# A change to a kernel

A Trainium2 kernel in raw Bass. Each change is traced through the code before it is run; then its result is given, and at the end why.

## The inputs

From the reference program:

~~~python
kernel_name = 'mk_decoder_preln_d4_seqx_r8_040d6f'
~~~

The reference program's inputs, by name, type and shape:

~~~text
x: float32 [8, 128, 128]
ctx_1024: float32 [8, 128, 128]
mask_BxS2_bf1: bool [8, 128]
L0_attn_ln_w: float32 [128]
L0_attn_ln_b: float32 [128]
L0_attn_W_in: float32 [128, 512]
L0_attn_conv_w: float32 [256, 1, 4]
L0_attn_conv_b: float32 [256]
L0_attn_W_xproj: float32 [256, 136]
L0_attn_W_dt: float32 [8, 256]
L0_attn_b_dt: float32 [256]
L0_attn_A_log: float32 [256, 64]
L0_attn_D: float32 [256]
L0_attn_W_out: float32 [256, 128]
L0_xattn_W_q: float32 [128, 128]
L0_xattn_W_kv: float32 [128, 256]
L0_xattn_W_c: float32 [128, 128]
L0_ffn_gate_weight: float32 [8, 128]
L0_ffn_w_gate: float32 [8, 64, 128]
L0_ffn_w_up: float32 [8, 64, 128]
L0_ffn_w_down: float32 [8, 128, 64]
L0_ffn_ws_gate: float32 [128, 128]
L0_ffn_ws_up: float32 [128, 128]
L0_ffn_ws_down: float32 [128, 128]
L1_attn_qkv_w: float32 [384, 128]
L1_attn_qkv_b: float32 [384]
L1_attn_proj_w: float32 [128, 128]
L1_attn_proj_b: float32 [128]
L1_attn_rel_pos_emb: float32 [255, 128]
L1_xattn_W: float32 [128, 256]
L1_xattn_b: float32 [128]
L1_ffn_Wg: float32 [128, 16]
L1_ffn_bg: float32 [16]
L1_ffn_bias: float32 [16]
L1_ffn_W1: float32 [16, 128, 256]
L1_ffn_b1: float32 [16, 256]
L1_ffn_W2: float32 [16, 256, 128]
L1_ffn_b2: float32 [16, 128]
L2_attn_wq: float32 [128, 128]
L2_attn_wk: float32 [128, 32]
L2_attn_wv: float32 [128, 32]
L2_attn_wo: float32 [128, 128]
L2_xattn_w_sim: float32 [384]
L2_xattn_b_sim: float32 [1]
L2_xattn_W_qv: float32 [512, 128]
L2_xattn_b_qv: float32 [128]
L2_ffn_ln1_w: float32 [128]
L2_ffn_ln1_b: float32 [128]
L2_ffn_ln2_w: float32 [128]
L2_ffn_ln2_b: float32 [128]
L2_ffn_Wqkv: float32 [128, 384]
L2_ffn_bqkv: float32 [384]
L2_ffn_Wo: float32 [128, 128]
L2_ffn_bo: float32 [128]
L2_ffn_gate_W: float32 [128, 8]
L2_ffn_fc1_w: float32 [8, 512, 128]
L2_ffn_fc1_b: float32 [8, 512]
L2_ffn_fc2_w: float32 [8, 128, 512]
L2_ffn_fc2_b: float32 [8, 128]
L3_attn_W_attn: float32 [128, 256]
L3_attn_b_attn: float32 [256]
L3_attn_W_k2: float32 [128, 128]
L3_attn_b_k2: float32 [128]
L3_attn_W_proj: float32 [128, 128]
L3_attn_b_proj: float32 [128]
L3_xattn_Wq: float32 [128, 128]
L3_xattn_bq: float32 [128]
L3_xattn_Wk: float32 [128, 128]
L3_xattn_bk: float32 [128]
L3_xattn_Wv: float32 [128, 128]
L3_xattn_bv: float32 [128]
L3_xattn_Wo: float32 [128, 128]
L3_xattn_bo: float32 [128]
L3_ffn_shared_up: float32 [512, 128]
L3_ffn_shared_gate: float32 [512, 128]
L3_ffn_shared_down: float32 [128, 512]
L3_ffn_routed_up: float32 [7, 512, 128]
L3_ffn_routed_gate: float32 [7, 512, 128]
L3_ffn_routed_down: float32 [7, 128, 512]
L3_ffn_router_w: float32 [7, 128]
~~~

## The kernel

This version passes the check below. Parts that the changes do not touch are left out, as marked.

~~~python
from contextlib import ExitStack
import numpy as np
import concourse.bass as bass
from concourse import mybir
F32 = mybir.dt.float32
BF16 = mybir.dt.bfloat16
U8 = mybir.dt.uint8
U32 = mybir.dt.uint32
ACT = mybir.ActivationFunctionType
ALU = mybir.AluOpType
AX = mybir.AxisListType
B, S, D = 8, 128, 128
T = B * S
HALF = 512
H, DH = 16, 8
HG = 4
NG = H // HG
# ... lines 18 to 20 left out
INNER, STATE, RANK, TAPS = 256, 64, 8, 4
IC = INNER // 128
FREQ = S // 2 + 1
class Steps:
    def __init__(self, sem):
        self.sem, self.n, self.i, self.k = sem, 0, None, 0
    def inc(self, instruction):
        instruction.then_inc(self.sem, 1)
        if self.i is None:
            self.n += 1
            return self.n
        self.k += 1
        return self.i * self.per + (self.n + self.k)
    def done(self, engine, instruction):
        engine.wait_ge(self.sem, self.inc(instruction))
# ... lines 36 to 42 left out
    def __init__(self, sem, depth, spare=0):
        self.sem, self.depth, self.spare = sem, depth, spare
        self.start = depth + spare
# ... lines 46 to 50 left out
    table, at = {}, 0
# ... lines 52 to 79 left out
ROWS_AT, ROWS_N = layout(ROWS)
# ... lines 81 to 84 left out
        def sb(name, shape, dt=F32):
            return ctx.enter_context(nc.sbuf_tensor(name, shape, dt))
        def sem(name):
            return ctx.enter_context(nc.semaphore(name))
        self.X = sb("X", [S, B, D])
        self.XN = sb("XN", [S, B, D])
        self.XNT = sb("XNT", [D, T])
# ... lines 92 to 110 left out
        self.pe_steps, self.act_steps = Steps(sem("pe_steps")), Steps(sem("act_steps"))
        self.dve_steps, self.pool_steps = Steps(sem("dve_steps")), Steps(sem("pool_steps"))
# ... lines 113 to 122 left out
        self.proj, self.evac = sem("proj"), sem("evac")
        self.n_proj = self.n_evac = self.n_values = 0
# ... lines 125 to 137 left out
        self.sem = sem
    def w(self, name, rows=slice(0, 128)):
        for table, pack in ((MAMBA_AT, self.mamba_pack), (SMALL_AT, self.small_pack)):
            if name in table:
                at, n = table[name]
                return pack[rows, at:at + n]
        raise KeyError(name)
    def row(self, name):
        at, n = ROWS_AT[name]
# ... lines 147 to 165 left out
        def _(pool):
            for ring in m.rings["pool"]:
                pool.sem_inc(ring.sem, ring.start)
            nc.gpsimd.memset(m.neghalf[:], -0.5)
        @block.tensor
        def _(pe):
            for ring in m.rings["tensor"]:
                pe.sem_inc(ring.sem, ring.start)
        @block.scalar
        def _(act):
            for ring in m.rings["scalar"]:
                act.sem_inc(ring.sem, ring.start)
# ... lines 178 to 183 left out
            nc.vector.tensor_copy(m.identb[:], m.w("ident"))
            nc.vector.tensor_tensor(m.select2[:], m.w("ident")[:, 0:STATE], m.w("ident")[:, STATE:], ALU.add)
def norm_stage(nc, m, src, dst, weight=None, bias=None):
    with ExitStack() as ctx:
        norm = Norm(nc, m, ctx, src, dst, weight, bias)
        norm.emit(ctx.enter_context(nc.Block()))
class Norm:
    def __init__(self, nc, m, ctx, src, dst, weight=None, bias=None):
        n = m.n_norm
        m.n_norm += 1
        self.nc, self.m, self.n, self.src, self.dst, self.weight, self.bias = nc, m, n, src, dst, weight, bias
        self.stats = ctx.enter_context(nc.sbuf_tensor(f"stats{n}", [S, B, 6], F32))
        self.mv = ctx.enter_context(nc.sbuf_tensor(f"mv{n}", [S, B, 2], F32))
        self.ve = ctx.enter_context(nc.sbuf_tensor(f"ve{n}", [S, B], F32))
        self.rstd = ctx.enter_context(nc.sbuf_tensor(f"rstd{n}", [S, B], F32))
        self.ps = ctx.enter_context(nc.psum_tensor(f"norm_ps{n}", [D, T], F32))
    def emit(self, block, ready=(None, None)):
        nc, m, n, src, dst, ps = self.nc, self.m, self.n, self.src, self.dst, self.ps
        stats, mv, ve, rstd, weight, bias = self.stats, self.mv, self.ve, self.rstd, self.weight, self.bias
        HB = B // 2
# ... lines 204 to 236 left out
        def _(pool):
            for half in range(2):
                bs = slice(half * HB, (half + 1) * HB)
                pool.wait_ge(m.stats_ready, 2 * n + half + 1)
                nc.gpsimd.tensor_tensor(rstd[:, bs], ve[:, bs], m.neghalf[:, bs], ALU.pow).then_inc(m.rstd_ready, 1)
        @block.tensor
        def _(pe):
            for b in range(B):
                pe.wait_ge(m.normed, n * B + b + 1)
                t = nc.tensor.transpose(ps[:, b * S:(b + 1) * S], dst[:, b, :], m.w("ident"))
                if b % 4 == 3:
                    t.then_inc(m.turned, 1)
        @block.scalar
        def _(act):
            act.wait_ge(m.turned, 2 * n + 2)
            copy_turned(nc.scalar, 1)
def project(nc, m, jobs):
    with ExitStack() as ctx:
        ps = [ctx.enter_context(nc.psum_tensor(f"proj_ps{m.n_proj}_{i}", [128, HALF], F32)) for i in range(4)]
        block = ctx.enter_context(nc.Block())
# ... lines 257 to 260 left out
        cols = lambda half: slice(half * HALF, (half + 1) * HALF)
# ... lines 262 to 290 left out
        ps = [[ctx.enter_context(nc.psum_tensor(f"in_ps{call}_{i}_{k}", [128, HALF], F32))
               for k in range(2 if turn else 1)] for i in range(slots)]
# ... lines 293 to 296 left out
        block = ctx.enter_context(nc.Block())
# ... lines 298 to 301 left out
        cols = lambda half: slice(half * HALF, (half + 1) * HALF)
# ... lines 303 to 363 left out
def attend(nc, m, QT, KT, V, O, bias=None, token_masks=None):
# ... lines 365 to 367 left out
    scale = float(DH) ** -0.5
    with ExitStack() as ctx:
        sb = lambda name, shape, dt=F32: ctx.enter_context(nc.sbuf_tensor(f"{name}_a{call}", shape, dt))
# ... lines 371 to 379 left out
        block = ctx.enter_context(nc.Block())
        ident = m.w("ident")
# ... lines 382 to 390 left out
        def _(pool):
            with pool.Fori(0, B // 2) as i:
                for lane in range(2):
                    pool.wait_ge(m.scored.sem, i * SC + (U0 + NG * lane + NG))
                    at = bass.ds(i * (2 * S) + lane * S, S)
# ... lines 396 to 402 left out
        def _(pe):
            def score(i, u):
# ... lines 405 to 410 left out
                if token_masks is not None:
                    qm, km = token_masks
                    at = bass.ds(i * (2 * S) + u // NG * S, S)
# ... lines 414 to 480 left out
        def _(act):
            def exp(i, u):
                n = i * SC + (U0 + u)
                act.wait_ge(m.shifted.sem, m.shifted.ended(n))
                nc.scalar.activation(shifted[u % 4][:], shifted[u % 4][:], ACT.Exp,
                                     scale=scale).then_inc(m.exped.sem, 1)
# ... lines 487 to 499 left out
def out_project(nc, m, O, weight, bias_row=None, bias_times=1.0, target=None, norm=None):
    Y = m.X if target is None else target
    n = m.n_tail
    m.n_tail += 1
    with ExitStack() as ctx:
        OT = ctx.enter_context(nc.sbuf_tensor(f"OT{n}", [D, T], F32))
        ps = ctx.enter_context(nc.psum_tensor(f"tail_t{n}", [D, T], F32))
        py = ctx.enter_context(nc.psum_tensor(f"tail_y{n}", [S, B, D], F32))
        norm = Norm(nc, m, ctx, *(norm or (m.X, m.XN)))
        block = ctx.enter_context(nc.Block())
        ready = []
# ... lines 511 to 513 left out
        halves = [slice(0, HALF), slice(HALF, T)]
        @block.tensor
        def _(pe):
            for b in range(B):
                t = nc.tensor.transpose(ps[:, b * S:(b + 1) * S], O[:, b, :], m.w("ident"))
                if b % 4 == 3:
                    t.then_inc(m.proj, 1)
            for b in range(B):
# ... lines 522 to 524 left out
                if b % 4 == 3:
                    t.then_inc(m.proj, 1)
        @block.scalar
        def _(act):
            for half in range(2):
                act.wait_ge(m.proj, base_p + half + 1)
                nc.scalar.activation(OT[:, halves[half]], ps[:, halves[half]], ACT.Copy).then_inc(m.evac, 1)
        @block.vector
        def _(dve):
            if bias_row is not None:
                m.dve_steps.done(dve, nc.vector.scalar_tensor_tensor(
                    out=Y[:], in0=bcast_mid(bias_row, B), scalar=bias_times, in1=Y[:], op0=ALU.mult, op1=ALU.add))
            for half in range(2):
                dve.wait_ge(m.proj, base_p + 3 + half)
                bs = slice(4 * half, 4 * half + 4)
                ready.append((m.dve_steps.sem, m.dve_steps.inc(
# ... lines 541 to 552 stand in the diff
                                                             "table_stored"))
        widened, cleared = m.sem("mask_widened"), m.sem("masks_cleared")
        tab = m.dram["rel_table"]
        @block.sync
        def _(sp):
            sp.wait_ge(copied, 1)
            sp.dma_start(tab, tableT[:]).then_inc(stored, 16)
            sp.wait_ge(stored, 16)
            sp.dma_start(m.pos_bias[:], bass.AP(tab.tensor, tab.offset, [[1, S], [2 * S, H], [1, S]])
                         ).then_inc(m.bias_loaded, 16)
        @block.vector
        def _(dve):
# ... lines 565 to 569 left out
            nc.vector.tensor_reduce(table[:], m.rel[:].rearrange("p c (h d) -> p c h d", h=H), AX.X,
                                    ALU.add).then_inc(summed, 1)
        @block.tensor
        def _(pe):
            pe.wait_ge(summed, 1)
# ... lines 575 to 584 stand in the diff
            act.wait_ge(widened, 1)
            nc.scalar.activation(m.q_mask[0:1, :], mask[0:1, :], ACT.Copy)
            nc.scalar.activation(m.k_mask[0:1, :], mask[0:1, :], ACT.Copy, scale=BIG)
        @block.gpsimd
        def _(pool):
            pool.wait_ge(widened, 1)
# ... lines 591 to 605 stand in the diff
        def _(pe):
            for b in range(B):
                for k, (source, w) in enumerate(terms):
                    t = nc.tensor.matmul(py[:, b, :], source(b), w, start=(k == 0), stop=(k == len(terms) - 1))
                if b % 4 == 3:
                    t.then_inc(m.proj, 1)
        @block.vector
        def _(dve):
# ... lines 614 to 617 left out
            for half in range(2):
                dve.wait_ge(m.proj, base + half + 1)
                bs = slice(4 * half, 4 * half + 4)
                ready.append((m.dve_steps.sem, m.dve_steps.inc(
# ... lines 622 to 624 left out
def mamba_stage(nc, m):
    norm_stage(nc, m, m.X, m.XN)
    norm_stage(nc, m, m.XN, m.O, m.w("ln_w"), m.w("ln_b"))
    with ExitStack() as outer:
        sb = lambda name, shape, dt=F32: outer.enter_context(nc.sbuf_tensor(name, shape, dt))
        u = sb("u", [128, IC, T])
        gate = sb("gate", [128, IC, T])
        delta = sb("delta", [128, IC, T])
        du = sb("du", [128, IC, T])
# ... lines 634 to 757 stand in the diff
    h = [[sb(f"h{c}{p}", [128, T]) for p in range(2)] for c in range(IC)]
    hC = [[sb(f"hC{c}{p}", [128, T]) for p in range(2)] for c in range(IC)]
    Cs = [sb(f"Cs{p}", [128, T]) for p in range(2)]
# ... lines 761 to 767 stand in the diff
    fed, scanned, weighed = Ring(m.sem("fed"), 4), Ring(m.sem("scanned"), 4), Ring(m.sem("c_weighed"), 4)
    first_summed, others_summed, summed1 = m.sem("first_summed"), m.sem("others_summed"), m.sem("summed1")
    halves = [slice(0, HALF), slice(HALF, T)]
    with nc.Block() as block:
        @block.gpsimd
        def _(pool):
            for ring in (weighed,):
                pool.sem_inc(ring.sem, ring.start)
            for c in range(IC):
# ... lines 777 to 783 stand in the diff
                pe.sem_inc(ring.sem, ring.start)
        @block.scalar
        def _(act):
            for ring in (c_copied, decayed):
                act.sem_inc(ring.sem, ring.start)
        @block.vector
        def _(dve):
            for ring in (fed, scanned):
                dve.sem_inc(ring.sem, ring.start)
            dve.sem_inc(first_summed, 1)
    with nc.Block() as block:
        @block.tensor
        def _(pe):
            def spread(out, n, c):
                for half in range(2):
                    for part, row in ((m.select2[:, bass.ds(n, 1)], BC[c]),
                                      (m.identb[:, bass.ds(n + c * STATE, 1)], BC[2])):
# ... lines 801 to 813 stand in the diff
                    if k != 2:
                        pe.wait_ge(weighed.sem, i * (2 * PASS) + (2 * k + 1))
                        add(0, p).then_inc(others_summed, 1)
                    pe.wait_ge(fed.sem, i * (2 * PASS) + (2 * k + 4))
                    spread(Bp, n, 0).then_inc(spread_b.sem, 1)
                    pe.wait_ge(c_copied.sem, n + 2)
                    spread(Cp, n, 1).then_inc(spread_c.sem, 1)
                    pe.wait_ge(weighed.sem, i * (2 * PASS) + (2 * k + 2))
                    add(1, p).then_inc(summed1, 1)
# ... lines 823 to 830 stand in the diff
                for k in range(PASS):
                    n, p = i * PASS + k, k % 2
                    for c in range(IC):
                        use = i * (2 * PASS) + (2 * k + c)
                        act.wait_ge(scanned.sem, scanned.free(use))
                        nc.scalar.activation(
                            decay[c][p][:, :, 1:S], delta[:, c, :].rearrange("p (b s) -> p b s", b=B)[:, :, 1:S],
                            ACT.Exp, scale=A[:, c, bass.ds(n, 1)]).then_inc(decayed.sem, 1)
                        if c == 0:
                            act.wait_ge(spread_c.sem, spread_c.ended(n))
                            act.wait_ge(weighed.sem, i * (2 * PASS) + (2 * k + 2))
                            nc.scalar.activation(Cs[p][:], Cp[:], ACT.Copy).then_inc(c_copied.sem, 1)
        @block.vector
        def _(dve):
            with dve.Fori(0, STATE // PASS) as i:
                for k in range(PASS):
                    n, p = i * PASS + k, k % 2
                    dve.wait_ge(spread_b.sem, spread_b.ended(n))
                    for c in range(IC):
                        use = i * (2 * PASS) + (2 * k + c)
                        dve.wait_ge(scanned.sem, scanned.ended(use) - 2)
                        nc.vector.tensor_tensor(inp[c][:], du[:, c, :], Bp[:], ALU.mult).then_inc(fed.sem, 1)
                    for c in range(IC):
                        use = i * (2 * PASS) + (2 * k + c)
# ... lines 855 to 858 left out
                            h[c][p][:], decay[c][p][:].rearrange("p b s -> p (b s)"), inp[c][:], 0.0,
                            ALU.mult, ALU.add).then_inc(scanned.sem, 1)
                    if k == 1:
# ... lines 862 to 871 stand in the diff
                for k in range(PASS):
                    n, p = i * PASS + k, k % 2
                    pool.wait_ge(c_copied.sem, c_copied.ended(n))
                    for c in range(IC):
                        use = i * (2 * PASS) + (2 * k + c)
                        pool.wait_ge(scanned.sem, scanned.ended(use))
                        if c == 1:
                            pool.wait_ge(summed1, n + 1)
                        elif k == 2:
                            pool.wait_ge(first_summed, i + 2)
                        else:
                            pool.wait_ge(others_summed, i * (PASS - 1) + (k + 1 - k // 2))
                        nc.gpsimd.tensor_tensor(hC[c][p][:], h[c][p][:], Cs[p][:], ALU.mult).then_inc(weighed.sem, 1)
    ps_ctx.close()
class Route:
    def __init__(self, nc, m, ctx, E, weight, kind, comb, rows=()):
        self.nc, self.m, self.E, self.weight, self.kind, self.comb, self.rows = nc, m, E, weight, kind, comb, rows
# ... lines 889 to 891 left out
        sb = lambda name, shape, dt=F32: ctx.enter_context(nc.sbuf_tensor(f"{name}_r{n}", shape, dt))
# ... lines 893 to 895 left out
        self.ps = ctx.enter_context(nc.psum_tensor(f"logits{n}", [S, B, EP], F32))
    def emit(self, block):
        nc, m, n, E, EP, kind, comb = self.nc, self.m, self.n, self.E, self.EP, self.kind, self.comb
        val, eq, best, index, indexf = self.val, self.eq, self.best, self.index, self.indexf
        wt, tmp, ps = self.wt, self.tmp, self.ps
# ... lines 901 to 955 left out
        def _(pe):
            for b in range(B):
                t = nc.tensor.matmul(ps[:, b, 0:E], m.XNT[:, b * S:(b + 1) * S], self.weight, start=True, stop=True)
            t.then_inc(m.logits_done, 1)
# ... lines 960 to 971 left out
def expert_stage(nc, m, layer, routed, FC, kind, func, weights, rows=(), b2=None, gated=False, last=False):
    E = 8 if gated else routed
    EP = 16 if E > 8 else 8
# ... lines 975 to 980 left out
    F = FC * 128
    down = 2 * F if gated else F
    with ExitStack() as ctx:
        sb = lambda name, shape, dt=F32: ctx.enter_context(nc.sbuf_tensor(f"{name}_e{call}", shape, dt))
        comb = sb("comb", [S, B, EP])
        route = Route(nc, m, ctx, routed, m.w(f"{layer}_router"), kind, comb[:], rows)
        W = [sb(f"W{i}", [128, down + F + (0 if gated else FC)]) for i in range(2)]
        hid = [sb(f"hid{i}", [128, FC, HALF]) for i in range(2)]
        silu = [sb(f"silu{i}", [128, HALF]) for i in range(2)]
        G = [ctx.enter_context(nc.psum_tensor(f"G{call}_{i}", [128, HALF], F32)) for i in range(2)]
        U = [ctx.enter_context(nc.psum_tensor(f"U{call}_{i}", [128, HALF], F32)) for i in range(2)] if gated else G
        Y = [ctx.enter_context(nc.psum_tensor(f"Y{call}_{i}", [S, B // 2, D], F32)) for i in range(2)]
        norm = None if last else Norm(nc, m, ctx, m.X, m.XN)
        block = ctx.enter_context(nc.Block())
# ... lines 995 to 998 left out
        def _(sp):
            with sp.Fori(0, E // 2) as i:
                for e in range(2):
                    sp.wait_ge(m.y_done.sem, i * 4 + m.y_done.ended(S0 + 2 * e - 3))
                    sp.dma_start(W[e][:], weights[bass.ds(i * 2 + e, 1)].squeeze(0)).then_inc(m.w_loaded[e], 16)
        @block.tensor
        def _(pe):
            with pe.Fori(0, E // 2) as i:
                def up(s):
# ... lines 1008 to 1010 left out
                    for fc in range(FC):
                        u = unit(i, s, fc)
                        pe.wait_ge(m.act_done.sem, m.act_done.free(u + U0))
                        at = slice(fc * 128, (fc + 1) * 128)
                        cols = slice(half * HALF, (half + 1) * HALF)
                        t = nc.tensor.matmul(G[fc % 2][:], W[e][:, at], m.XNT[:, cols], start=True, stop=True)
                        if gated:
                            pe.wait_ge(m.h_done.sem, m.h_done.free(u + H0))
                            at = slice(F + fc * 128, F + (fc + 1) * 128)
# ... lines 1020 to 1079 left out
        done = m.added.ended(8 * (E0 + E) - 1)
        ready = ((m.added.sem, done - 4), (m.added.sem, done))
# ... lines 1082 to 1091 left out
                    t = nc.tensor.transpose(norm.ps[0:EP, b * S:(b + 1) * S], comb[:, b, :], m.w("ident"))
# ... lines 1093 to 1103 left out
            def _(act):
                for half in range(2):
                    act.wait_ge(m.comb_turned, k + half + 1)
                    cols = slice(half * HALF, (half + 1) * HALF)
                    nc.scalar.activation(combT[:, cols], norm.ps[0:EP, cols], ACT.Copy).then_inc(m.comb_copied, 1)
# ... lines 1109 to 1122 left out
    cols = lambda half: slice(half * HALF, (half + 1) * HALF)
    with ExitStack() as ctx:
        sb = lambda name, shape, dt=F32: ctx.enter_context(nc.sbuf_tensor(f"{name}_f0", shape, dt))
# ... lines 1126 to 1128 left out
        at = lambda c: slice(c * 128, (c + 1) * 128)
# ... lines 1130 to 1164 left out
            def _(act):
                for u, (c, half) in enumerate(units):
                    act.wait_ge(m.proj, base_p + u + 1)
                    nc.scalar.activation(hid[:, c, cols(half)], G[u % 2][:], ACT.Silu)
                    nc.scalar.activation(up[:, c, cols(half)], U[u % 2][:], ACT.Copy).then_inc(m.evac, 1)
            @block.gpsimd
            def _(pool):
                for u, (c, half) in enumerate(units):
                    pool.wait_ge(m.evac, base_e + u + 1)
                    x = hid[:, c, cols(half)]
                    nc.gpsimd.tensor_tensor(x, x, up[:, c, cols(half)], ALU.mult).then_inc(hid_ready, 1)
# ... lines 1176 to 1186 left out
        add_products(nc, m, [((lambda b, c=c: hid[:, c, b * S:(b + 1) * S]), wd[:, at(c)]) for c in range(C)])
def cross_attention0(nc, m):
    with ExitStack() as ctx:
        sb = lambda name, shape, dt=F32: ctx.enter_context(nc.sbuf_tensor(f"{name}_x0", shape, dt))
# ... lines 1191 to 1199 left out
        sb = lambda name, shape, dt=F32: ctx.enter_context(nc.sbuf_tensor(f"{name}_a1", shape, dt))
# ... lines 1201 to 1203 left out
        bias = sb("bias", [S, H, S])
        ps_ctx = ExitStack()
        ps = [ps_ctx.enter_context(nc.psum_tensor(f"bias_ps{g}", [S, HALF], F32)) for g in range(NG)]
        base = m.n_proj
# ... lines 1208 to 1210 left out
            def _(dve):
                dve.wait_ge(m.bias_loaded, 16)
                nc.vector.scalar_tensor_tensor(out=m.pos_bias[:], in0=m.pos_bias[:], scalar=float(DH) ** 0.5,
                                               in1=bcast_mid(m.w("causal_flip"), H), op0=ALU.mult,
                                               op1=ALU.add).then_inc(m.bias_scaled, 1)
            @block.tensor
            def _(pe):
                pe.wait_ge(m.bias_scaled, 1)
                for g in range(NG):
                    nc.tensor.matmul(ps[g][:], m.w("flip"), m.pos_bias[:, g * BN:(g + 1) * BN, :], start=True,
                                     stop=True).then_inc(m.proj, 1)
            @block.scalar
            def _(act):
                for g in range(NG):
                    act.wait_ge(m.proj, base + g + 1)
                    nc.scalar.activation(bias[:, g * BN:(g + 1) * BN, :], ps[g][:].rearrange("p (h k) -> p h k", h=BN),
                                         ACT.Copy)
# ... lines 1228 to 1230 left out
        attend(nc, m, QT, KT, V, m.O, bias=lambda g: bias[:, g * HG:(g + 1) * HG, :])
# ... lines 1232 to 1237 left out
            def _(dve):
                m.dve_steps.done(dve, nc.vector.tensor_reduce(
                    mean[:], m.CT[:].rearrange("p (b s) -> p b s", b=B), AX.X, ALU.add))
                nc.vector.tensor_scalar(mean[:], mean[:], 1.0 / S, None, ALU.mult)
# ... lines 1242 to 1249 left out
        sb = lambda name, shape, dt=F32: ctx.enter_context(nc.sbuf_tensor(f"{name}_a2", shape, dt))
# ... lines 1251 to 1255 left out
        attend(nc, m, QT, KT, V, m.O, bias=m.causal)
# ... lines 1257 to 1259 left out
        sb = lambda name, shape, dt=F32: outer.enter_context(nc.sbuf_tensor(f"{name}_x2", shape, dt))
# ... lines 1261 to 1265 left out
        steps = m.dve_steps
        halves = [slice(0, HALF), slice(HALF, T)]
# ... lines 1268 to 1306 left out
                    nc.tensor.transpose(small[0:B, 128:256], best[:], m.w("ident")).then_inc(m.proj, 2)
                @block.scalar
                def _(act):
                    act.wait_ge(steps.sem, v["shift"])
                    nc.scalar.activation(P[:], P[:], ACT.Exp).then_inc(m.evac, 1)
                    act.wait_ge(steps.sem, v["bshift"])
                    nc.scalar.activation(batt[:], batt[:], ACT.Exp).then_inc(m.evac, 1)
# ... lines 1314 to 1323 left out
                    nc.tensor.transpose(small[:, 0:B], batt[:], m.w("ident", slice(0, B))[:, 0:B]).then_inc(m.proj, 1)
                    for b in range(B):
                        t = nc.tensor.transpose(pt[:, b * S:(b + 1) * S], P[:, b, :], m.w("ident"))
# ... lines 1327 to 1361 left out
        add_products(nc, m, [((lambda b, f=f: f[:, b * S:(b + 1) * S]), w[:, k * D:(k + 1) * D])
                             for k, f in enumerate((m.XNT, F2, F3, F4))], bias_row=m.row("L2x_b"))
# ... lines 1364 to 1366 left out
        sb = lambda name, shape, dt=F32: ctx.enter_context(nc.sbuf_tensor(f"{name}_b2", shape, dt))
# ... lines 1368 to 1371 left out
        attend(nc, m, QT, KT, V, m.O, bias=m.causal)
# ... lines 1373 to 1376 left out
        def _(dve):
            nc.vector.tensor_tensor(m.X[:], m.X[:], m.XN[:], ALU.add)
# ... lines 1379 to 1382 left out
        sb = lambda name, shape, dt=F32: ctx.enter_context(nc.sbuf_tensor(f"{name}_a3", shape, dt))
# ... lines 1384 to 1387 left out
        attend(nc, m, QT, KT, V, m.O, bias=m.causal)
# ... lines 1389 to 1394 left out
                def _(pe):
                    for b in range(B):
                        t = nc.tensor.transpose(later[0:S - 1, b, :], m.XNT[:, b * S + 1:(b + 1) * S], m.w("ident"))
                    t.then_inc(m.proj, 1)
                @block.vector
                def _(dve):
                    dve.wait_ge(m.proj, base + 1)
                    v4 = lambda a: a.rearrange("p b (h d) -> p b h d", h=H)
                    for b in range(B):
                        heads = lambda a: a[0:S - 1, b, :].rearrange("p (h d) -> p h d", h=H)
                        nc.vector.tensor_tensor(V[0:S - 1, b, :, 0:DH], heads(later), heads(m.O), ALU.subtract)
# ... lines 1406 to 1408 left out
            def _(dve):
                nc.vector.scalar_tensor_tensor(out=m.O[:], in0=O2[:], scalar=m.w("row1"), in1=m.O[:], op0=ALU.mult,
                                               op1=ALU.add)
# ... lines 1412 to 1493 left out
            def _(act):
                act.wait_ge(steps.sem, v["shift"])
                nc.scalar.activation(wt[:], wt[:], ACT.Exp).then_inc(m.evac, 2)
# ... lines 1497 to 1508 left out
        def _(pe):
            for b in range(B):
                t = nc.tensor.matmul(ps[:, b, :], source[:, b * S:(b + 1) * S], weight, start=True, stop=True)
                if b % 4 == 3:
                    t.then_inc(m.proj, 1)
        @block.vector
        def _(dve):
            for half in range(2):
                dve.wait_ge(m.proj, base + half + 1)
                bs = slice(4 * half, 4 * half + 4)
                nc.vector.tensor_tensor(out[:, bs, :], ps[:, bs, :], bcast_mid(bias_row, B // 2), ALU.add)
# ... lines 1520 to 1530 left out
            def _(sp):
                if stages < 3:
                    sp.wait_ge(m.bias_loaded, 16)
                sp.dma_start(dram["out"], m.X[:]).then_inc(m.stored, 16)
                sp.wait_ge(m.stored, 16)
# ... lines 1536 to 1639 left out
def kernel(**inputs):
# ... lines 1641 to 1654 left out
    dram = {name: nc.dram_tensor(name, list(v.shape), mybir.dt.from_np(v.dtype), kind="ExternalInput").ap()
            for name, v in arrays.items()}
    dram["rel_table"] = nc.dram_tensor("rel_table", [H, 2 * S], F32, kind="Internal").ap()
# ... lines 1658 to 1661 left out
~~~

## The check

Each version is built for the chip and then run in the instruction-level simulator with its race detector on. The run must end, and the outputs must be finite and agree with the reference within bounds. A version can fail by a data race, a semaphore race, a deadlock, NaN or inf, wrong values, a read of memory that it has not written, or a refusal by the build. The simulator fills memory that was never written with NaN and refuses most reads of bytes that still belong to an earlier tile.

## Change 1, to the kernel above

~~~diff
--- before.py
+++ after.py
@@ -541,12 +541,11 @@
                     nc.vector.tensor_tensor(Y[:, bs, :], Y[:, bs, :], py[:, bs, :], ALU.add))))
         norm.emit(block, ready)
 class EarlyWork:
-    def __init__(self, nc, m, ctx):
-        self.nc, self.m = nc, m
+    def __init__(self, nc, m, ctx, ps):
+        self.nc, self.m, self.ps = nc, m, ps[0:H, 0:2 * S]
         self.table = ctx.enter_context(nc.sbuf_tensor("table", [128, 2, H], F32))
         self.tableT = ctx.enter_context(nc.sbuf_tensor("tableT", [H, 2 * S], F32))
         self.mask = m.O[:].rearrange("p b d -> p (b d)")
-        self.ps = ctx.enter_context(nc.psum_tensor("table_ps", [H, 2 * S], F32))
     def emit(self, block):
         nc, m, table, tableT, mask, ps = self.nc, self.m, self.table, self.tableT, self.mask, self.ps
         summed, turned, copied, stored = (m.sem(n) for n in ("table_summed", "table_turned", "table_copied",
@@ -575,10 +574,11 @@
             for c in range(2):
                 t = nc.tensor.transpose(ps[:, c * 128:(c + 1) * 128], table[:, c, :], m.w("ident"))
             t.then_inc(turned, 1)
+            pe.wait_ge(copied, 1)
         @block.scalar
         def _(act):
             act.wait_ge(turned, 1)
-            nc.scalar.activation(tableT[:], ps[:], ACT.Copy).then_inc(copied, 1)
+            nc.scalar.activation(tableT[:], ps, ACT.Copy).then_inc(copied, 1)
             act.wait_ge(m.loaded_rest, 96)
             nc.scalar.activation(mask, m.mask8[:], ACT.Copy).then_inc(widened, 1)
             act.wait_ge(cleared, 1)
@@ -591,15 +591,12 @@
             view = mask.rearrange("p (b s) -> p b s", b=B)
             for out, name in ((m.masked_cos, "rope0c"), (m.masked_sin, "rope0s")):
                 nc.gpsimd.tensor_tensor(out[:], view, bcast_mid(m.w(name), B), ALU.mult)
-def add_products(nc, m, terms, extra=None, bias_row=None, norm=True, early=False):
+def add_products(nc, m, terms, extra=None, bias_row=None, norm=True):
     with ExitStack() as ctx:
         py = ctx.enter_context(nc.psum_tensor(f"sum_y{m.n_proj}", [S, B, D], F32))
         norm = Norm(nc, m, ctx, m.X, m.XN) if norm else None
-        early = EarlyWork(nc, m, ctx) if early else None
         block = ctx.enter_context(nc.Block())
         ready = []
-        if early is not None:
-            early.emit(block)
         base = m.n_proj
         m.n_proj += 2
         @block.tensor
@@ -634,124 +631,199 @@
         A = sb("A", [128, IC, STATE])
         BC = [sb(f"BC{i}", [2 * STATE, T], BF16) for i in range(3)]
         y = sb("y", [128, IC, T])
-        with ExitStack() as ctx:
-            pre = lambda name, shape, dt=F32: ctx.enter_context(nc.sbuf_tensor(name, shape, dt))
-            padded = [pre(f"padded{c}", [128, B, S + TAPS - 1]) for c in range(IC)]
-            conv = pre("conv", [128, IC, T])
-            BCf = pre("BCf", [2 * STATE, T])
-            dt_low = pre("dt_low", [RANK, T])
-            conv_w = m.w("conv_w").rearrange("p (c k) -> p c k", c=IC)
-            with nc.Block() as block:
-                @block.gpsimd
-                def _(pool):
+        mamba_inputs(nc, m, u, gate, delta, du, A, BC, y)
+        Y = [outer.enter_context(nc.psum_tensor(f"Y{c}", [128, T], F32)) for c in range(IC)]
+        scan_block(nc, m, outer, delta, du, A, BC, y, Y)
+        mamba_output(nc, m, gate, y, Y)
+def mamba_inputs(nc, m, u, gate, delta, du, A, BC, y):
+    with ExitStack() as ctx:
+        sb = lambda name, shape, dt=F32: ctx.enter_context(nc.sbuf_tensor(name, shape, dt))
+        ps = lambda name, rows=128: ctx.enter_context(nc.psum_tensor(name, [rows, HALF], F32))
+        padded = [sb(f"padded{c}", [128, B, S + TAPS - 1]) for c in range(IC)]
+        conv = sb("conv", [128, IC, T])
+        BCf, dt_low = sb("BCf", [2 * STATE, T]), sb("dt_low", [RANK, T])
+        low, e, w, ln_w = (sb(name, [128, IC, T]) for name in ("low", "e", "w", "ln_w_"))
+        rest, mid = sb("rest", [2 * STATE, T]), sb("mid", [2 * STATE, T], BF16)
+        Xp, Gp, Dp = ([ps(f"{name}{c}") for c in range(IC)] for name in ("Xp", "Gp", "Dp"))
+        BCp, DTp = ps("BCp"), ps("DTp", RANK)
+        (pads_ready, x_done, x_copied, g_done, g_copied, conv_done, u_ready, dt_done, dt_copied, bc_done, bc_copied,
+         delta_done, delta_copied, low_ready, e_ready, w_ready, ln_ready, delta_ready, high_ready, rest_ready,
+         mid_ready) = (m.sem(f"mamba_{n}") for n in (
+             "pads_ready", "x_done", "x_copied", "g_done", "g_copied", "conv_done", "u_ready", "dt_done", "dt_copied",
+             "bc_done", "bc_copied", "delta_done", "delta_copied", "low_ready", "e_ready", "w_ready", "ln_ready",
+             "delta_ready", "high_ready", "rest_ready", "mid_ready"))
+        is_b, is_c = slice(0, STATE), slice(STATE, 2 * STATE)
+        conv_w = m.w("conv_w").rearrange("p (c k) -> p c k", c=IC)
+        W_in, W_dt = m.w("W_in"), m.w("W_dt", slice(0, RANK))
+        W_x = m.w("W_xproj").rearrange("p (c n) -> p c n", c=IC)
+        cols = [slice(0, HALF), slice(HALF, T)]
+        HB = B // 2
+        halves = range(2)
+        block = ctx.enter_context(nc.Block())
+        @block.tensor
+        def _(pe):
+            for ps, at, done, copied in ((Xp, 0, x_done, x_copied), (Gp, INNER, g_done, g_copied)):
+                for h in halves:
                     for c in range(IC):
-                        nc.gpsimd.memset(padded[c][:, :, 0:TAPS - 1], 0.0)
-            W_in = m.w("W_in")
-            jobs = [((lambda half, c=c: padded[c][:, 4 * half:4 * half + 4, TAPS - 1:]),
-                     [W_in[:, c * 128:(c + 1) * 128]], [m.XNT[:]], None) for c in range(IC)]
-            jobs += [(gate[:, c, :], [W_in[:, INNER + c * 128:INNER + (c + 1) * 128]], [m.XNT[:]], None, ACT.Silu)
-                     for c in range(IC)]
-            project(nc, m, jobs)
-            with nc.Block() as block:
-                @block.vector
-                def _(dve):
-                    for k in range(TAPS):
-                        for c in range(IC):
-                            out = conv[:, c, :].rearrange("p (b s) -> p b s", b=B)
-                            tap = padded[c][:, :, k:k + S]
-                            if k == 0:
-                                t = nc.vector.tensor_scalar(out, tap, conv_w[:, c, 0:1], m.w("conv_b")[:, c:c + 1],
-                                                            ALU.mult, ALU.add)
-                            else:
-                                t = nc.vector.scalar_tensor_tensor(out=out, in0=tap, scalar=conv_w[:, c, k:k + 1],
-                                                                   in1=out, op0=ALU.mult, op1=ALU.add)
-                            v = m.dve_steps.inc(t)
-                        dve.wait_ge(m.dve_steps.sem, v)
-                v_conv = m.dve_steps.n
-                @block.scalar
-                def _(act):
-                    act.wait_ge(m.dve_steps.sem, v_conv)
-                    nc.scalar.activation(u[:], conv[:], ACT.Silu)
-            W_x = m.w("W_xproj").rearrange("p (c n) -> p c n", c=IC)
-            project(nc, m, [(dt_low[:], [W_x[:, c, 0:RANK] for c in range(IC)], [u[:, c, :] for c in range(IC)], None),
-                            (BCf[:], [W_x[:, c, RANK:] for c in range(IC)], [u[:, c, :] for c in range(IC)], None)])
-            W_dt = m.w("W_dt", slice(0, RANK))
-            project(nc, m, [(delta[:, c, :], [W_dt[:, c * 128:(c + 1) * 128]], [dt_low[:]], m.w("b_dt")[:, c:c + 1])
-                            for c in range(IC)])
-            softplus_and_split(nc, m, delta, u, du, A, BC, BCf, ctx)
-        scan_block(nc, m, outer, delta, du, A, BC, y)
-        with nc.Block() as block:
-            @block.vector
-            def _(dve):
+                        if h:
+                            pe.wait_ge(copied, c + 1)
+                        weight = W_in[:, at + c * 128:at + (c + 1) * 128]
+                        nc.tensor.matmul(ps[c][:], weight, m.XNT[:, cols[h]], start=True, stop=True).then_inc(done, 1)
+            for h in halves:
+                pe.wait_ge(u_ready, h + 1)
+                if h:
+                    pe.wait_ge(bc_copied, 1)
+                for ps, at, done in ((DTp, slice(0, RANK), dt_done), (BCp, slice(RANK, RANK + 2 * STATE), bc_done)):
+                    for c in range(IC):
+                        t = nc.tensor.matmul(ps[:], W_x[:, c, at], u[:, c, cols[h]], start=(c == 0), stop=(c == IC - 1))
+                    t.then_inc(done, 1)
+                pe.wait_ge(dt_copied, h + 1)
+                if h:
+                    pe.wait_ge(delta_copied, IC)
                 for c in range(IC):
-                    v = m.dve_steps.inc(nc.vector.scalar_tensor_tensor(
-                        out=y[:, c, :], in0=u[:, c, :], scalar=m.w("Dskip")[:, c:c + 1], in1=y[:, c, :],
-                        op0=ALU.mult, op1=ALU.add))
-                dve.wait_ge(m.dve_steps.sem, v)
-                nc.vector.tensor_tensor(y[:], y[:], gate[:], ALU.mult)
-        W_out = m.w("W_out").rearrange("p (c n) -> p c n", c=IC)
-        add_products(nc, m, [((lambda b, c=c: y[:, c, b * S:(b + 1) * S]), W_out[:, c, :]) for c in range(IC)],
-                     extra=m.XN[:], early=True)
-def softplus_and_split(nc, m, delta, u, du, A, BC, BCf, ctx):
-    pre = lambda name, shape, dt=F32: ctx.enter_context(nc.sbuf_tensor(name, shape, dt))
-    low, e, w, ln_w = (pre(name, [128, IC, T]) for name in ("low", "e", "w", "ln_w_"))
-    rest, mid = pre("rest", [2 * STATE, T]), pre("mid", [2 * STATE, T], BF16)
-    e_ready, w_ready, ln_ready, low_ready = (m.sem(n) for n in ("e_ready", "w_ready", "ln_ready", "low_ready"))
-    high_ready, rest_ready, mid_ready = (m.sem(n) for n in ("high_ready", "rest_ready", "mid_ready"))
-    is_b, is_c = slice(0, STATE), slice(STATE, 2 * STATE)
-    with nc.Block() as block:
+                    nc.tensor.matmul(Dp[c][:], W_dt[:, c * 128:(c + 1) * 128], dt_low[:, cols[h]], start=True,
+                                     stop=True).then_inc(delta_done, 1)
+        @block.scalar
+        def _(act):
+            for h in halves:
+                for c in range(IC):
+                    act.wait_ge(x_done, h * IC + c + 1)
+                    nc.scalar.activation(padded[c][:, h * HB:(h + 1) * HB, TAPS - 1:],
+                                         Xp[c][:].rearrange("p (b s) -> p b s", b=HB), ACT.Copy).then_inc(x_copied, 1)
+            for h in halves:
+                for c in range(IC):
+                    act.wait_ge(g_done, h * IC + c + 1)
+                    nc.scalar.activation(gate[:, c, cols[h]], Gp[c][:], ACT.Silu).then_inc(g_copied, 1)
+            for h in halves:
+                act.wait_ge(conv_done, (h + 1) * IC)
+                nc.scalar.activation(u[:, :, cols[h]], conv[:, :, cols[h]], ACT.Silu).then_inc(u_ready, 1)
+                act.wait_ge(dt_done, h + 1)
+                nc.scalar.activation(dt_low[:, cols[h]], DTp[:], ACT.Copy).then_inc(dt_copied, 1)
+                act.wait_ge(bc_done, h + 1)
+                nc.scalar.activation(BCf[:, cols[h]], BCp[:], ACT.Copy).then_inc(bc_copied, 1)
+                for c in range(IC):
+                    act.wait_ge(delta_done, h * IC + c + 1)
+                    nc.scalar.activation(delta[:, c, cols[h]], Dp[c][:], ACT.Identity,
+                                         bias=m.w("b_dt")[:, c:c + 1]).then_inc(delta_copied, 1)
+            act.wait_ge(bc_copied, 2)
+            for rows, out in ((is_b, BC[0]), (is_c, BC[1])):
+                nc.scalar.activation(out[rows, :], BCf[rows, :], ACT.Copy).then_inc(high_ready, 1)
+            for h in halves:
+                act.wait_ge(low_ready, h + 1)
+                nc.scalar.activation(e[:, :, cols[h]], low[:, :, cols[h]], ACT.Exp).then_inc(e_ready, 1)
+            a = A[:].rearrange("p c n -> p (c n)")
+            m.act_steps.done(act, nc.scalar.activation(a, m.w("A_log"), ACT.Exp))
+            nc.scalar.activation(a, a, ACT.Copy, scale=-1.0)
+            for h in halves:
+                act.wait_ge(w_ready, h + 1)
+                nc.scalar.activation(ln_w[:, :, cols[h]], w[:, :, cols[h]], ACT.Ln).then_inc(ln_ready, 1)
+            act.wait_ge(rest_ready, 2)
+            nc.scalar.activation(mid[:], rest[:], ACT.Copy).then_inc(mid_ready, 1)
+            act.wait_ge(u_ready, 2)
+            nc.scalar.activation(y[:, 0, :], u[:, 0, :], ACT.Copy, scale=m.w("Dskip")[:, 0:1])
+            act.wait_ge(mid_ready, 1)
+            nc.scalar.activation(BC[0][is_c, :], mid[is_b, :], ACT.Copy)
+            nc.scalar.activation(BC[1][is_b, :], mid[is_c, :], ACT.Copy)
         @block.vector
         def _(dve):
             steps = m.dve_steps
-            both = range(IC)
-            for c in both:
-                nc.vector.scalar_tensor_tensor(out=low[:, c, :], in0=delta[:, c, :], scalar=-1.0, in1=delta[:, c, :],
+            before = [None] * IC
+            dve.wait_ge(pads_ready, IC)
+            for h in halves:
+                for k in range(TAPS):
+                    for c in range(IC):
+                        if k == 0:
+                            dve.wait_ge(x_copied, h * IC + c + 1)
+                        else:
+                            dve.wait_ge(steps.sem, before[c])
+                        out = conv[:, c, cols[h]].rearrange("p (b s) -> p b s", b=HB)
+                        tap = padded[c][:, h * HB:(h + 1) * HB, k:k + S]
+                        if k == 0:
+                            t = nc.vector.tensor_scalar(out, tap, conv_w[:, c, 0:1], m.w("conv_b")[:, c:c + 1],
+                                                        ALU.mult, ALU.add)
+                        else:
+                            t = nc.vector.scalar_tensor_tensor(out=out, in0=tap, scalar=conv_w[:, c, k:k + 1],
+                                                               in1=out, op0=ALU.mult, op1=ALU.add)
+                        if k == TAPS - 1:
+                            t.then_inc(conv_done, 1)
+                        else:
+                            before[c] = steps.inc(t)
+            at = lambda a, h: a[:, :, cols[h]]
+            for h in halves:
+                dve.wait_ge(delta_copied, (h + 1) * IC)
+                nc.vector.scalar_tensor_tensor(out=at(low, h), in0=at(delta, h), scalar=-1.0, in1=at(delta, h),
                                                op0=ALU.mult, op1=ALU.min).then_inc(low_ready, 1)
-            for c in both:
-                dve.wait_ge(e_ready, c + 1)
-                nc.vector.tensor_scalar(w[:, c, :], e[:, c, :], 1.0, None, ALU.add).then_inc(w_ready, 1)
-            for c in both:
-                dve.wait_ge(w_ready, c + 1)
-                v = steps.inc(nc.vector.scalar_tensor_tensor(out=low[:, c, :], in0=w[:, c, :], scalar=-1.0,
-                                                             in1=e[:, c, :], op0=ALU.add, op1=ALU.subtract))
-            for c in both:
-                dve.wait_ge(steps.sem, v - 1 + c)
-                dve.wait_ge(ln_ready, c + 1)
-                steps.inc(nc.vector.tensor_tensor(low[:, c, :], ln_w[:, c, :], low[:, c, :], ALU.subtract))
-            for c in both:
-                dve.wait_ge(steps.sem, v + 1 + c)
-                steps.inc(nc.vector.scalar_tensor_tensor(out=delta[:, c, :], in0=delta[:, c, :], scalar=0.0,
-                                                         in1=low[:, c, :], op0=ALU.max, op1=ALU.add))
-            for c in both:
-                dve.wait_ge(steps.sem, v + 3 + c)
-                nc.vector.tensor_tensor(du[:, c, :], delta[:, c, :], u[:, c, :], ALU.mult)
-        @block.scalar
-        def _(act):
-            steps = m.act_steps
-            for rows, out in ((is_b, BC[0]), (is_c, BC[1])):
-                nc.scalar.activation(out[rows, :], BCf[rows, :], ACT.Copy).then_inc(high_ready, 1)
-            a = A[:].rearrange("p c n -> p (c n)")
-            steps.done(act, nc.scalar.activation(a, m.w("A_log"), ACT.Exp))
-            nc.scalar.activation(a, a, ACT.Copy, scale=-1.0)
-            for c in range(IC):
-                act.wait_ge(low_ready, c + 1)
-                nc.scalar.activation(e[:, c, :], low[:, c, :], ACT.Exp).then_inc(e_ready, 1)
-            for c in range(IC):
-                act.wait_ge(w_ready, c + 1)
-                nc.scalar.activation(ln_w[:, c, :], w[:, c, :], ACT.Ln).then_inc(ln_ready, 1)
-            act.wait_ge(rest_ready, 2)
-            nc.scalar.activation(mid[:], rest[:], ACT.Copy).then_inc(mid_ready, 1)
-            act.wait_ge(mid_ready, 1)
-            nc.scalar.activation(BC[0][is_c, :], mid[is_b, :], ACT.Copy)
-            nc.scalar.activation(BC[1][is_b, :], mid[is_c, :], ACT.Copy)
+            for h in halves:
+                dve.wait_ge(e_ready, h + 1)
+                nc.vector.tensor_scalar(at(w, h), at(e, h), 1.0, None, ALU.add).then_inc(w_ready, 1)
+            v = []
+            for h in halves:
+                dve.wait_ge(w_ready, h + 1)
+                v.append(steps.inc(nc.vector.scalar_tensor_tensor(out=at(low, h), in0=at(w, h), scalar=-1.0, in1=at(e, h),
+                                                                  op0=ALU.add, op1=ALU.subtract)))
+            for h in halves:
+                dve.wait_ge(steps.sem, v[h])
+                dve.wait_ge(ln_ready, h + 1)
+                v[h] = steps.inc(nc.vector.tensor_tensor(at(low, h), at(ln_w, h), at(low, h), ALU.subtract))
+            for h in halves:
+                dve.wait_ge(steps.sem, v[h])
+                nc.vector.scalar_tensor_tensor(out=at(delta, h), in0=at(delta, h), scalar=0.0, in1=at(low, h),
+                                               op0=ALU.max, op1=ALU.add).then_inc(delta_ready, 1)
+            dve.wait_ge(delta_ready, 2)
+            nc.vector.tensor_tensor(at(du, 1), at(delta, 1), at(u, 1), ALU.mult)
         @block.gpsimd
         def _(pool):
+            for c in range(IC):
+                nc.gpsimd.memset(padded[c][:, :, 0:TAPS - 1], 0.0).then_inc(pads_ready, 1)
+            nc.gpsimd.tensor_tensor(m.X[:], m.X[:], m.XN[:], ALU.add)
+            pool.wait_ge(u_ready, 2)
+            nc.gpsimd.tensor_scalar(y[:, 1, :], u[:, 1, :], m.w("Dskip")[:, 1:2], None, ALU.mult)
             for k, (rows, high) in enumerate(((is_b, BC[0]), (is_c, BC[1]))):
                 pool.wait_ge(high_ready, k + 1)
                 nc.gpsimd.tensor_tensor(rest[rows, :], BCf[rows, :], high[rows, :], ALU.subtract).then_inc(rest_ready, 1)
+            pool.wait_ge(delta_ready, 1)
+            nc.gpsimd.tensor_tensor(du[:, :, cols[0]], delta[:, :, cols[0]], u[:, :, cols[0]], ALU.mult)
             pool.wait_ge(mid_ready, 1)
             nc.gpsimd.tensor_tensor(BC[2][:], rest[:], mid[:], ALU.subtract)
-def scan_block(nc, m, outer, delta, du, A, BC, y):
+def mamba_output(nc, m, gate, y, Y):
+    W_out = m.w("W_out").rearrange("p (c n) -> p c n", c=IC)
+    with ExitStack() as ctx:
+        py = ctx.enter_context(nc.psum_tensor("mamba_y", [S, B, D], F32))
+        norm = Norm(nc, m, ctx, m.X, m.XN)
+        early = EarlyWork(nc, m, ctx, norm.ps)
+        gated = m.sem("mamba_gated")
+        block = ctx.enter_context(nc.Block())
+        base = m.n_proj
+        m.n_proj += 2
+        ready = []
+        @block.vector
+        def _(dve):
+            for half in range(2):
+                at = slice(half * HALF, (half + 1) * HALF)
+                v = m.dve_steps.inc(nc.vector.tensor_tensor(y[:, 0, at], y[:, 0, at], Y[0][:, at], ALU.add))
+                nc.vector.tensor_tensor(y[:, 1, at], Y[1][:, at], gate[:, 1, at], ALU.mult).then_inc(gated, 1)
+                dve.wait_ge(m.dve_steps.sem, v)
+                nc.vector.tensor_tensor(y[:, 0, at], y[:, 0, at], gate[:, 0, at], ALU.mult).then_inc(gated, 1)
+        early.emit(block)
+        @block.tensor
+        def _(pe):
+            for b in range(B):
+                if b % 4 == 0:
+                    pe.wait_ge(gated, 2 * (b // 4 + 1))
+                for c in range(IC):
+                    t = nc.tensor.matmul(py[:, b, :], y[:, c, b * S:(b + 1) * S], W_out[:, c, :], start=(c == 0),
+                                         stop=(c == IC - 1))
+                if b % 4 == 3:
+                    t.then_inc(m.proj, 1)
+        @block.vector
+        def _(dve):
+            for half in range(2):
+                dve.wait_ge(m.proj, base + half + 1)
+                bs = slice(4 * half, 4 * half + 4)
+                ready.append((m.dve_steps.sem, m.dve_steps.inc(
+                    nc.vector.tensor_tensor(m.X[:, bs, :], m.X[:, bs, :], py[:, bs, :], ALU.add))))
+        norm.emit(block, ready)
+def scan_block(nc, m, outer, delta, du, A, BC, y, Y):
     sb = lambda name, shape, dt=F32: outer.enter_context(nc.sbuf_tensor(name, shape, dt))
     decay = [[sb(f"decay{c}{p}", [128, B, S]) for p in range(2)] for c in range(IC)]
     inp = [sb(f"inp{c}", [128, T]) for c in range(IC)]
@@ -761,7 +833,6 @@
     ps_ctx = ExitStack()
     Bp = ps_ctx.enter_context(nc.psum_tensor("Bp", [128, T], F32))
     Cp = ps_ctx.enter_context(nc.psum_tensor("Cp", [128, T], F32))
-    Y = [ps_ctx.enter_context(nc.psum_tensor(f"Y{c}", [128, T], F32)) for c in range(IC)]
     PASS = 4
     spread_b, spread_c = Ring(m.sem("spread_b"), 1), Ring(m.sem("spread_c"), 1)
     c_copied, decayed = Ring(m.sem("c_copied"), 2), Ring(m.sem("decayed"), 4)
@@ -777,7 +848,6 @@
                 for p in range(2):
                     nc.gpsimd.memset(decay[c][p][:], 0.0)
                     nc.gpsimd.memset(hC[c][p][:], 0.0)
-            nc.gpsimd.memset(y[:, 0, :], 0.0)
         @block.tensor
         def _(pe):
             for ring in (spread_b, spread_c):
@@ -801,13 +871,15 @@
                         t = nc.tensor.matmul(out[:, halves[half]], part.to_broadcast([128, 128]),
                                              row[:, halves[half]], start=(row is BC[c]), stop=(row is BC[2]))
                 return t
-            def add(c, p, start=False, stop=False):
+            def add(c, p, stop=False):
                 for half in range(2):
                     t = nc.tensor.matmul(Y[c][:, halves[half]], m.w("ident"), hC[c][p][:, halves[half]],
-                                         start=start, stop=stop, skip_group_check=True)
+                                         start=False, stop=stop, skip_group_check=True)
                 return t
-            for c in range(IC):
-                add(c, 1, start=True)
+            for c, first in ((0, hC[0][1][:]), (1, y[:, 1, :])):
+                for half in halves:
+                    nc.tensor.matmul(Y[c][:, half], m.w("ident"), first[:, half], start=True, stop=False,
+                                     skip_group_check=True)
             with pe.Fori(0, STATE // PASS) as i:
                 for k in range(PASS):
                     n, p = i * PASS + k, k % 2
@@ -823,8 +895,7 @@
             pe.wait_ge(weighed.sem, 2 * STATE + weighed.depth)
             for c in range(IC):
                 add(c, 0)
-                t = add(c, 1, stop=True)
-            t.then_inc(summed1, 1)
+                add(c, 1, stop=True)
         @block.scalar
         def _(act):
             with act.Fori(0, STATE // PASS) as i:
@@ -862,10 +933,6 @@
                         dve.wait_ge(weighed.sem, i * (2 * PASS) + (2 * k - 1 + weighed.depth))
                         dve.wait_ge(first_summed, i + 1)
                         nc.vector.tensor_tensor(y[:, 0, :], y[:, 0, :], hC[0][0][:], ALU.add).then_inc(first_summed, 1)
-            dve.wait_ge(first_summed, STATE // PASS + 1)
-            dve.wait_ge(summed1, STATE + 1)
-            nc.vector.tensor_tensor(y[:, 0, :], y[:, 0, :], Y[0][:], ALU.add)
-            nc.vector.tensor_copy(y[:, 1, :], Y[1][:])
         @block.gpsimd
         def _(pool):
             with pool.Fori(0, STATE // PASS) as i:
~~~

### Trace

1. Hunks in order.
- `EarlyWork` drops `table_ps` and uses `norm.ps[0:H, 0:2*S]`.
- PE gains `pe.wait_ge(copied, 1)`; ACT reads `ps` as an AP.
- `add_products` loses `early`.
- `mamba_inputs` merges five blocks into one: 8 PSUM tensors, 21 semaphores, `X += XN` and `y = u*Dskip` moved here. `mamba_output` is new.
- `Y` moves from `ps_ctx` to `outer`.
- The memset of `y[:, 0, :]` goes.
- `Y[1]` is seeded from `y[:, 1, :]` by an identity matmul.
- The last `summed1` increment goes.
- The DVE tail and its two waits go.

2. Does PSUM fit? `mamba_inputs`: Xp, Gp, Dp are two tensors each, plus BCp and DTp; each row is 512×4 = 2048 bytes, 8 banks, freed before `Y`. Scan: Y 4 + Bp 2 + Cp 2 = 8. Output: Y 4 + `mamba_y` 2 + `norm.ps` 2 = 8. The Trainium skill, "PSUM — Partial Sum Buffer", gives 8 banks of 2 KiB: all three sums are exactly 16384 bytes. SBUF temporaries in `mamba_inputs` are the same tensors as those of the old inner stack; `y` was already in `outer`.

3. Xp and Gp reuse. At h=0 PE writes Xp0, Xp1 (`x_done` 1, 2). At h=1 `pe.wait_ge(copied, c + 1)` needs `x_copied` 1, then 2, raised by ACT's copies of Xp0 and Xp1. ACT waits `x_done` 1, 2, 3, 4, one per matmul. Gp runs the same numbers on `g_done` and `g_copied`. Each counter has one engine as source.

4. DTp, BCp, Dp. At h=0: `u_ready` 1, DTp group (`dt_done` 1), BCp group (`bc_done` 1), `dt_copied` 1, Dp0, Dp1 (`delta_done` 1, 2). Can h=1 overwrite DTp before ACT read it? PE has passed `pe.wait_ge(dt_copied, h + 1)` at h=0, so that read is complete. BCp is covered by `bc_copied` 1, both Dp by `delta_copied` 2. ACT waits `delta_done` 3, 4 at h=1. DTp is [8, 512] from `W_x[:, c, 0:8]` [128, 8]; BCp has 128 rows; `W_dt` and `dt_low` both span partitions 0-7.

5. Is there a cycle? ACT at h=0 needs `conv_done` 2, which needs `x_copied` 2 and `pads_ready` 2, the first Pool instructions. ACT raises `u_ready` 2 only after its h=0 delta copies, which need PE's h=0 work only. Pool waits `u_ready` 2, `high_ready` 1 and 2, `delta_ready` 1, `mid_ready` 1. ACT raises `mid_ready` after `rest_ready` 2, which Pool raises before it waits on `delta_ready`; `ln_ready` precedes ACT's `rest_ready` wait. Every chain ends.

6. Convolution chain. With `steps.n` = N at h=0: k=0 gives N+1, N+2; k=1 waits N+1, N+2 and gives N+3, N+4; k=2 gives N+5, N+6; k=3 waits those and raises `conv_done` 1, 2. At h=1 `x_copied` 3, 4 guard batches 4-7 of `padded`, and `conv_done` reaches 4 = `(h + 1) * IC`. Pad columns 0-2 and copied columns 3-130 are disjoint.

7. Softplus by halves. `low` h is written after `delta_copied` 2 or 4. ACT reads it after `low_ready`. DVE overwrites it after `w_ready` h+1, whose instruction waited `e_ready` h+1, so ACT's read is done. The `v[h]` waits order the two in-place updates; the write of `delta` h sits behind that chain and so after the first read of `delta` h. Is `u` ordered for `du`? DVE passed `delta_copied` 4, which descends through PE from `u_ready` 2. Pool waited `u_ready` 2 directly and `delta_ready` 1 for columns 0-511; DVE writes `delta` columns 512-1023 meanwhile, which are other bytes. `dve.wait_ge(delta_ready, 2)` closes the DVE half.

8. BC split. `act.wait_ge(bc_copied, 2)` precedes the reads of `BCf`. Pool reads rows `is_b` of `BC[0]` and `is_c` of `BC[1]` after `high_ready`; ACT's late copies write the opposite rows. `rest` is read on Pool after `mid_ready` 1, which descends from `rest_ready` 2. The `A` pair keeps `act_steps.done`.

9. New Pool and ACT operands. `m.X += m.XN` touches SBUF only; no other engine touches `X` or `XN` in this block, PE reads `XNT`. `XN` still holds the first norm, since the second writes `m.O`, so it equals the old `extra`. `tensor_scalar` on Pool and `scale=` on ACT take [128, 1] fp32 SBUF pointers. The Trainium skill, "ScalarE: Activation LUTs", allows scale as a per-partition pointer. Whether the builder accepts a pointer scale with `ACT.Copy` is not in the printed lines; the old code shows Copy only with an immediate scale, so a small build risk stays open. The biased copy uses `Identity`.

10. Who writes `y` before its first read? ACT writes `y[:, 0, :]`, Pool `y[:, 1, :]`, both after `u_ready` 2, two blocks before the scan body. This relies on block ends ordering engines, as the un-waited reads of `du` and `hC` across blocks do; the exit code is not printed. Values: channel 0 = u·D + DVE-added `hC[0][0]` + `Y[0]`; channel 1 = `Y[1]`, seeded with u·D. Each seed has `start=True` on its own bank, [128, 512], and later adds use `start=False`. Both sums equal the old ones before gating.

11. Removed waits. Pool's highest wait is `summed1` ≥ 64 at n=63; the loop raises it 64 times, so the dropped 65th increment served only the deleted DVE wait. The final adds and the last `y[:, 0, :]` add are read in the next block. `mamba_y` and `norm.ps` take the freed Bp and Cp banks, `Y` stays live.

12. `mamba_output`. Each DVE op has one PSUM input at most. `dve.wait_ge(m.dve_steps.sem, v)` orders the two writes of `y[:, 0, at]`. `gated` reaches 2 after half 0 and 4 after half 1, all from DVE; PE waits 2 at b=0 and 4 at b=4. `m.proj` reaches base+1 at b=3; DVE reads `py[:, 0:4]` (bank 0) while PE writes bank 1. The loop name `ps` in the PE closure is local to that function and the lambda is used earlier.

13. Shared `norm.ps`. The early transposes write partitions 0-15, columns 0-255 of bank 0; ACT reads them after `turned` 1. Can the norm transpose for b=0 overwrite them first? It stands later in PE's stream, behind `pe.wait_ge(copied, 1)`, and `copied` rides on the ACT copy itself. Does that wait block? `copied` needs `turned`, `summed` and DVE's early part, placed after the gating ops, none of which wait on PE. The first lines of DVE's early part and the half-0 `copy_turned` are left out; that copy follows `m.turned`, raised after b=3, hence after `copied`. `mask` aliases `m.O`, untouched by this norm.

14. Weighing. No traced step reached a failure. The riskiest new access is the reuse of `norm.ps` bank 0, closed by `pe.wait_ge(copied, 1)`; next is the DTp overwrite, closed by the h=0 `dt_copied` wait. What stays open is a build refusal of the pointer scale on Copy or of the full PSUM, then a race in unprinted lines. The version should pass.

Verdict before the run: it passes the check (chance of passing: 69 in 100).

### Result

The version failed with a data race.

~~~text
RaceCondition: Serialization hazard (Pool instruction with Q7 core 4 reading SBUF partitions 64-79 then Pool instruction with Q7 core 0 reading SBUF partitions 64-79): the earlier instruction is Pool instruction #15 and engine Pool is only synchronized with Pool instructions through #12 when the current instruction issues; two Q7 cores both reading, or both writing, the same 16 SBUF partitions at the same time can corrupt data and hang the Pool engine (seen on trn2 hardware). Make the Pool engine wait for the earlier instruction's completion before it issues the current one.
Earlier instruction:
I-419 :  PL TensorScalarPtr wait:S[mamba_u_ready]>=2 out=[dt.float32@y_set+1024:[[2048, 128], [1, 1024]]] in=[dt.float32@u_set+1024:[[2048, 128], [1, 1024]], dt.float32@mamba_pack_set+1311:[[1568, 128], [1, 1]]] op0=AluOpType.mult reverse0=False op1=AluOpType.bypass reverse1=False apply_transpose=False is_tensor_scalar_addr=False is_scalar_tensor_tensor=False is_tensor_tensor_scan=False negate_second_output=False 
Current instruction:
I-423 :  PL TensorTensor wait:S[mamba_high_ready]>=2 out=[dt.float32@rest_set+65536:[[1024, 64], [1, 1024]]] in=[dt.float32@BCf_set+65536:[[1024, 64], [1, 1024]], dt.bfloat16@BC1_set+65536:[[1024, 64], [1, 1024]]] op=AluOpType.subtract  update:S[mamba_rest_ready]++1
~~~

## Trying a fix

The message pairs Pool's `y[:, 1, :]` TensorScalarPtr, #15, whose core 4 reads partitions 64-79, with the `k = 1` subtraction into `rest[is_c, :]`. That operand starts at partition 64, so core 0 reads the same 16 partitions. `high_ready` comes from ACT and says nothing of #15. The change set this off by putting 128-partition Pool work before the subtraction. A repair must make Pool wait for #15's completion: `m.pool_steps.done` does it, and covers the earlier `m.X` add. The slip recurs: `du`, again with core 4 on partitions 64-79, waits only for `delta_ready` 1, which does not descend from `rest_ready`. A wait for `rest_ready` 2 is needed there; `BC[2]` already has it through `mid_ready`.

~~~diff
--- before.py
+++ after.py
@@ -778,8 +778,10 @@
             nc.gpsimd.tensor_tensor(m.X[:], m.X[:], m.XN[:], ALU.add)
             pool.wait_ge(u_ready, 2)
-            nc.gpsimd.tensor_scalar(y[:, 1, :], u[:, 1, :], m.w("Dskip")[:, 1:2], None, ALU.mult)
+            m.pool_steps.done(pool, nc.gpsimd.tensor_scalar(y[:, 1, :], u[:, 1, :], m.w("Dskip")[:, 1:2], None,
+                                                            ALU.mult))
             for k, (rows, high) in enumerate(((is_b, BC[0]), (is_c, BC[1]))):
                 pool.wait_ge(high_ready, k + 1)
                 nc.gpsimd.tensor_tensor(rest[rows, :], BCf[rows, :], high[rows, :], ALU.subtract).then_inc(rest_ready, 1)
+            pool.wait_ge(rest_ready, 2)
             pool.wait_ge(delta_ready, 1)
             nc.gpsimd.tensor_tensor(du[:, :, cols[0]], delta[:, :, cols[0]], u[:, :, cols[0]], ALU.mult)
~~~

Both places where the partition-to-core mapping changes now have a completion wait: one before the `rest` subtractions, one before `du`. Each waits on Pool's own earlier instructions, so no cycle arises. The first adds one `pool_steps` count, tracked by `Steps`; unprinted uses of that counter are a small risk. The larger risk is a fault in `mamba_output` or the scan that this race hid, since the message comes from `mamba_inputs`. Passing remains likely. Chance of passing: 83 in 100.

The patched version passed the check.

The run confirms that the two waits together clear the check; neither was run alone, and the patched version was not run on a chip. They cure the fault. The first stands earlier than it must: the `is_b` subtraction starts at partition 0 like its predecessor, so only the `is_c` one needs it. Placed there, it would keep the overlap now given up. The move of work to Pool is kept.

## Why change 1 failed

The deciding rule comes from the message: two Q7 cores must not both read, or both write, the same 16 partitions at once. The Trainium skill, "GPSIMD Engine Reference", says that consecutive Pool instructions are no barrier between cores. Whether the two cores meet on a chip depends on timing.

In the passing kernel these subtractions opened Pool's stream in their own block, with the ends of earlier blocks between them and earlier Pool work.

The trace in hindsight. Step 9 cleared the new Pool instructions on operand legality and "no other engine touches `X` or `XN`"; step 8 cleared the subtraction with "Pool reads rows `is_b` of `BC[0]` and `is_c` of `BC[1]` after `high_ready`". Both looked only for shared bytes and assumed, unchecked, that Pool neighbours on different tensors cannot interfere. No step listed Pool's stream by start partition, though the block prints it in order. Step 7 missed the `du` pair the same way.

Step 1's "five blocks" is six: the memset, three `project` calls, the convolution and the softplus. Of the risks that step 14 left open, the build accepted the pointer scale on `ACT.Copy` and the eight banks.

To carry over. When Pool instructions are merged into one block, list the partition ranges that each one reads and writes, in stream order. Where two read ranges or two written ranges overlap but start at different partitions, such as 0-127 and 64-127, so that different cores serve the same 16 partitions, check that the later instruction is ordered after the earlier one's completion, even if they share no tensor.
